# A change to a kernel

A Trainium2 kernel in Tile for eight cores. Each change is traced through the code before it is run; then its result is given, and at the end why.

## The reference

~~~python
import numpy as np
import jax
import jax.numpy as jnp
def _softmax(x, axis=-1):
    return jax.nn.softmax(x, axis=axis)
def _gelu(x):
    return jax.nn.gelu(x, approximate=True)
def _silu(x):
    return jax.nn.silu(x)
def _sigmoid(x):
    return jax.nn.sigmoid(x)
def _layernorm(x, axis=-1, eps=1e-05):
    m = jnp.mean(x, axis=axis, keepdims=True)
    v = jnp.var(x, axis=axis, keepdims=True)
    return (x - m) / jnp.sqrt(v + eps)
def _scatter_add(tgt, idx, src, axis=0):
    return tgt.at[idx].add(src)
def _segment_sum(src, seg, n):
    return jax.ops.segment_sum(src, seg, n)
kernel_name = 'mk_recurrent_d1_jaxref_r8_c84225'
def setup_float32(seed: int=0):
    np.random.seed(seed)
    _w = jnp.asarray
    def _L0_attn_setup():
        import jax, jax.numpy as jnp
        import numpy as np
        H = 16
        EPS = 1e-12
        def _l2norm(t):
            n = jnp.sqrt(jnp.sum(t * t, axis=-1, keepdims=True))
            return t / jnp.maximum(n, EPS)
        key = jax.random.key(0)
        ks = jax.random.split(key, 7)
        B, L, D = (2, 256, 128)
        s = 0.02
        return {'x': jax.random.normal(ks[0], (B, L, D), dtype=jnp.float32), 'Wq': jax.random.normal(ks[1], (D, D), dtype=jnp.float32) * s, 'Wk': jax.random.normal(ks[2], (D, D), dtype=jnp.float32) * s, 'Wv': jax.random.normal(ks[3], (D, D), dtype=jnp.float32) * s, 'Wo': jax.random.normal(ks[4], (D, D), dtype=jnp.float32) * s, 'Wb': jax.random.normal(ks[5], (D, H), dtype=jnp.float32) * s, 'bb': jnp.zeros((H,), dtype=jnp.float32)}
    _L0_attn_in = _L0_attn_setup()
    def _L0_ffn_setup():
        import jax, jax.numpy as jnp
        import numpy as np
        B, S, D, F, E = (8, 128, 128, 512, 8)
        EPS = 1e-05
        key = jax.random.key(0)
        ks = jax.random.split(key, 4)
        s = 0.02
        return {'input_features': jax.random.normal(ks[0], (B, S, D), jnp.float32), 'centroids': jax.random.normal(ks[1], (E, D), jnp.float32) * 0.1, 'ln_g': jnp.ones((E, D), jnp.float32), 'ln_b': jnp.zeros((E, D), jnp.float32), 'w1': jax.random.normal(ks[2], (E, D, F), jnp.float32) * s, 'b1': jnp.zeros((E, F), jnp.float32), 'w2': jax.random.normal(ks[3], (E, F, D), jnp.float32) * s, 'b2': jnp.zeros((E, D), jnp.float32)}
    _L0_ffn_in = _L0_ffn_setup()
    _d = {'L0_attn_x': _L0_attn_in['x'], 'L0_attn_Wq': _L0_attn_in['Wq'], 'L0_attn_Wk': _L0_attn_in['Wk'], 'L0_attn_Wv': _L0_attn_in['Wv'], 'L0_attn_Wo': _L0_attn_in['Wo'], 'L0_attn_Wb': _L0_attn_in['Wb'], 'L0_attn_bb': _L0_attn_in['bb'], 'L0_ffn_centroids': _L0_ffn_in['centroids'], 'L0_ffn_ln_g': _L0_ffn_in['ln_g'], 'L0_ffn_ln_b': _L0_ffn_in['ln_b'], 'L0_ffn_w1': _L0_ffn_in['w1'], 'L0_ffn_b1': _L0_ffn_in['b1'], 'L0_ffn_w2': _L0_ffn_in['w2'], 'L0_ffn_b2': _L0_ffn_in['b2']}
    _x0 = _d['L0_attn_x']
    _d['L0_attn_x'] = jax.random.normal(jax.random.fold_in(jax.random.key(0), 1), (8, 512, 128), dtype=_x0.dtype)
    del _x0
    return _d
def reference_float32(L0_attn_x, L0_attn_Wq, L0_attn_Wk, L0_attn_Wv, L0_attn_Wo, L0_attn_Wb, L0_attn_bb, L0_ffn_centroids, L0_ffn_ln_g, L0_ffn_ln_b, L0_ffn_w1, L0_ffn_b1, L0_ffn_w2, L0_ffn_b2):
    def _L0_attn_ref(x, Wq, Wk, Wv, Wo, Wb, bb):
        import jax, jax.numpy as jnp
        import numpy as np
        H = 16
        EPS = 1e-12
        def _l2norm(t):
            n = jnp.sqrt(jnp.sum(t * t, axis=-1, keepdims=True))
            return t / jnp.maximum(n, EPS)
        B, L, Dm = x.shape
        Dh = Dm // H
        q = (x @ Wq).reshape(B, L, H, Dh)
        k = (x @ Wk).reshape(B, L, H, Dh)
        v = (x @ Wv).reshape(B, L, H, Dh)
        beta = jax.nn.sigmoid(x @ Wb + bb)
        q = _l2norm(q)
        k = _l2norm(k)
        scores = jnp.einsum('blhd,bthd->bhlt', q, k)
        scores = scores * beta.transpose(0, 2, 1)[:, :, None, :]
        mask = jnp.tril(jnp.ones((L, L), dtype=scores.dtype))
        scores = scores * mask
        out = jnp.einsum('bhlt,bthe->blhe', scores, v).reshape(B, L, Dm)
        return out @ Wo
    def _L0_ffn_ref(input_features, centroids, ln_g, ln_b, w1, b1, w2, b2):
        import jax, jax.numpy as jnp
        import numpy as np
        B, S, D, F, E = (8, 128, 128, 512, 8)
        EPS = 1e-05
        x = input_features.reshape(-1, D)
        aff = jax.lax.stop_gradient(x @ centroids.T)
        eid = jnp.argmax(aff, axis=-1)
        alpha = jax.nn.sigmoid(jnp.sum(x * centroids[eid], axis=-1, keepdims=True))
        mu = jnp.mean(x, axis=-1, keepdims=True)
        var = jnp.mean((x - mu) ** 2, axis=-1, keepdims=True)
        xn = (x - mu) * jax.lax.rsqrt(var + EPS)
        xln = xn * ln_g[eid] + ln_b[eid]
        onehot = jax.nn.one_hot(eid, E, dtype=x.dtype)
        ffn = jnp.zeros_like(x)
        for e in range(E):
            h = jax.nn.relu(xln @ w1[e] + b1[e])
            ffn = ffn + onehot[:, e:e + 1] * (h @ w2[e] + b2[e])
        out = x + alpha * ffn
        return out.reshape(input_features.shape)
    x = L0_attn_x
    xn = _layernorm(x, axis=-1)
    s = _L0_attn_ref(xn, L0_attn_Wq, L0_attn_Wk, L0_attn_Wv, L0_attn_Wo, L0_attn_Wb, L0_attn_bb)
    g = _silu(_L0_ffn_ref(xn, L0_ffn_centroids, L0_ffn_ln_g, L0_ffn_ln_b, L0_ffn_w1, L0_ffn_b1, L0_ffn_w2, L0_ffn_b2))
    x = x + s * g
    return x
_drawn_inputs = setup_float32
def setup_float32(seed=0):
    import zlib
    import numpy as np
    out = dict(_drawn_inputs(seed))
    spreads = {'L0_attn_bb': (0.0, 0.746),
     'L0_ffn_ln_g': (1.0, 0.6),
     'L0_ffn_ln_b': (0.0, 0.8),
     'L0_ffn_b1': (0.0, 0.8),
     'L0_ffn_b2': (0.0, 0.586)}
    factors = {'L0_attn_Wb': 5.661, 'L0_ffn_centroids': 3.4, 'L0_ffn_w1': 6.354, 'L0_ffn_w2': 4.988}
    for name, (base, spread) in spreads.items():
        noise = np.random.default_rng([zlib.crc32(name.encode()), seed]).standard_normal(out[name].shape)
        drawn = base * np.exp(spread * noise) if base else spread * noise
        out[name] = jnp.asarray(drawn.astype(out[name].dtype))
    for name, factor in factors.items():
        out[name] = (out[name] * factor).astype(out[name].dtype)
    return out
def setup_inputs():
    return {k: jnp.asarray(v).astype(jnp.bfloat16) for k, v in setup_float32(0).items()}
def reference(**inputs):
    out = reference_float32(**{k: v.astype(jnp.float32) for k, v in inputs.items()})
    return jax.tree.map(lambda v: v.astype(jnp.bfloat16), out)
~~~

## The kernel

This version passes the check below. Lines that stand in the diff are not repeated here, as marked.

~~~python
import numpy as np
import ml_dtypes
import concourse.bass as bass
from concourse import mybir
# ... lines 5 to 54 stand in the diff
    for k, v in d.items():
        off[k] = (o, v.shape[1])
        o += v.shape[1]
        cols.append(np.asarray(v, dtype=np.float32))
    arr = np.concatenate(cols, axis=1).astype(npdt)
    dram = nc.inline_tensor(arr, name=name)
    t = pool.tile([128, o], dt, name=name + "_sb")
    eng.dma_start(out=t[:], in_=dram[:, :])
    return {k: t[:, a:a + n] for k, (a, n) in off.items()}
def kernel(tc, ins, outs):
    nc = tc.nc
# ... lines 66 to 103 stand in the diff
        cc = sb.tile([8, 128], F32, name="cc")
        V.tensor_scalar(cc[:], cent[:], csum[:], None, op0=ALU.subtract)
# ... lines 106 to 214 stand in the diff
        kt = sb.tile([128, NT, 128], BF, name="kt")
        fm = []
        for n, (src, dst) in enumerate(((pq, qt), (pk, kt))):
            V.tensor_tensor(dst[:].rearrange("p i (h d) -> p (i h) d", d=8), src[:].rearrange("p (a d) -> p a d", d=8),
                            rs[:, n, :].unsqueeze(2).broadcast_to([128, 64, 8]), op=ALU.mult)
            pt = ps(BF)
            for i in range(NT):
                T.transpose(pt[:, i * 128:(i + 1) * 128], dst[:, i, :], C["ident"])
            f = sb.tile([128, 512], BF, name=f"fm{n}")
            S.copy(f[:], pt[:, 0:512])
            fm.append(f)
        qn, kn = fm
        kx = sb.tile([128, 16, 4, 32], BF, name="kx")
        for j in range(4):
            V.tensor_scalar(kx[:, :, j, :], kn[:].rearrange("p (c t) -> p c t", t=32), C["hm4"][:, j:j + 1], None, op0=ALU.mult)
# ... lines 230 to 321 stand in the diff
~~~

## The check

Each version is built for the chip and then run in the instruction-level simulator with its race detector on. The run must end, and the outputs must be finite and agree with the reference within bounds. A version can fail by a data race, a semaphore race, a deadlock, NaN or inf, wrong values, a read of memory that it has not written, or a refusal by the build. The simulator fills memory that was never written with NaN and refuses most reads of bytes that still belong to an earlier tile. Tile gives a tile its slot at its first write; tiles of one tag take their slots in the order in which the code first writes them, while other ready work may be reordered; a deadlock over slots is found when the kernel is built.

## Change 1, to the kernel above

~~~diff
--- before.py
+++ after.py
@@ -5,50 +5,33 @@
 F32 = mybir.dt.float32
 BF = mybir.dt.bfloat16
 FH = mybir.dt.float16
+I32 = mybir.dt.int32
+I16 = mybir.dt.int16
 ALU = mybir.AluOpType
 ACT = mybir.ActivationFunctionType
 AX = mybir.AxisListType
 EPS = 1e-5
 NT = 4
 NE = 8
-CAP = 128
 def input_shard_spec():
     return {"L0_attn_x": (("core_a", "core_b", "hbm"), None, None)}
 def _consts():
     p = np.arange(128)
     bf = {}
     bf["ident"] = np.eye(128)
-    bf["bones"] = (p[:, None] // 8 == p[None, :] // 8)
-    bf["triu"] = (p[:, None] <= p[None, :])
-    bf["ones"] = np.ones((128, 128))
-    bf["causal"] = (p[:, None] % 32 <= np.arange(32)[None, :])
-    bf["smask"] = ((p[:, None] // 8) % 4 == np.arange(32)[None, :] // 8)
-    bf["vmask"] = (p[:, None] // 32 == (p[None, :] // 8) % 4)
-    bsel = np.zeros((128, 4, 128))
-    for c in range(4):
-        bsel[c, c, :] = 1
-    bf["bsel"] = bsel.reshape(128, 512)
-    e16 = np.zeros((128, 128))
-    for h in range(16):
-        e16[h, h * 8:h * 8 + 8] = 1
-    bf["e16"] = e16
-    rep = np.zeros((128, 4, 128))
-    for r in range(4):
-        rep[:, r, :] = p[:, None] == 32 * r + p[None, :] % 32
-    bf["rep"] = rep.reshape(128, 512)
+    bf["triu"] = p[:, None] <= p[None, :]
+    bf["row01"] = np.repeat((p[:, None] < 2), 128, axis=1)
+    cb = np.zeros((128, 32))
+    cb[0] = np.tile(512 * (np.arange(8) - 4), 4)
+    cb[1] = -1
+    bf["cbase"] = cb
+    bf["bones"] = p[:, None] // 8 == p[None, :] // 8
+    bf["bones16"] = p[:, None] // 8 == np.arange(16)[None, :]
+    bf["causal"] = p[:, None] % 32 <= np.arange(32)[None, :]
     f32 = {}
-    f32["hm4"] = ((p[:, None] // 8) % 4 == np.arange(4)[None, :])
-    f32["sidx"] = p[:, None] + 128 * np.arange(8)[None, :]
-    f32["rank"] = np.tile(8 - np.arange(8), (128, 4))
-    f32["mh"] = np.full((128, 128), -0.5)
-    keep = np.ones((128, 32, 16))
-    keep[:, :, 0] = 0
-    f32["keep"] = keep.reshape(128, 512)
-    fh = {}
-    fh["identh"] = np.eye(128)
-    fh["onesh"] = np.ones((128, 128))
-    fh["iota"] = np.tile(np.arange(1024), (128, 1))
-    return bf, f32, fh
+    f32["hm4"] = (p[:, None] // 8) % 4 == np.arange(4)[None, :]
+    f32["sidx"] = p[:, None] + 512 * (np.arange(8)[None, :] - 4)
+    return bf, f32
 def _pack(nc, pool, eng, d, dt, npdt, name):
     off, cols = {}, []
     o = 0
@@ -66,38 +49,57 @@
     out = outs[0]
     V, S, G, T = nc.vector, nc.scalar, nc.gpsimd, nc.tensor
     x_d = ins["L0_attn_x"]
+    def after(later, earlier):
+        tc.add_manual_dep(later.ins, earlier.ins.name,
+                          mybir.DependencyInfo(mybir.DependencyClass.NoSync, mybir.DependencyReason.DATA), reason="order")
     with tc.sbuf_pool(name="sb", bufs=1) as sb, tc.psum_pool(name="ps", bufs=8) as pp:
-        def ps(dt=F32, n=512, name="bank"):
-            t = pp.tile([128, 512], F32, tag="bank", name=name) if dt == F32 else pp.tile([128, 1024], dt, tag="bank", name=name)
-            return t
+        def ps(dt=F32, name="bank"):
+            return pp.tile([128, 512 if dt == F32 else 1024], dt, tag="bank", name=name)
         xt = sb.tile([128, NT, 128], BF, name="xt")
-        nc.sync.dma_start(out=xt[:], in_=x_d[0, :, :].rearrange("(i p) d -> p i d", p=128))
-        cb, cf, ch = _consts()
+        nc.sync.dma_start(out=xt[:], in_=x_d[0, :, :].rearrange("(p i) d -> p i d", i=NT))
+        cb, cf = _consts()
         C = _pack(nc, sb, nc.scalar, cb, BF, ml_dtypes.bfloat16, "cbf")
-        C.update(_pack(nc, sb, nc.scalar, cf, F32, np.float32, "cf32"))
-        C.update(_pack(nc, sb, nc.gpsimd, ch, FH, np.float16, "cf16"))
         cent = sb.tile([8, 128], BF, name="cent")
         nc.sync.dma_start(out=cent[:], in_=ins["L0_ffn_centroids"][:, :])
         W = {}
-        for k in ("Wq", "Wk", "Wv", "Wo"):
+        for k, eng in (("Wq", nc.sync), ("Wk", nc.scalar), ("Wv", nc.sync)):
             W[k] = sb.tile([128, 128], BF, name=k)
-            nc.sync.dma_start(out=W[k][:], in_=ins["L0_attn_" + k][:, :])
+            eng.dma_start(out=W[k][:], in_=ins["L0_attn_" + k][:, :])
         wb = sb.tile([128, 16], BF, name="wb")
-        nc.sync.dma_start(out=wb[:], in_=ins["L0_attn_Wb"][:, :])
-        bb = sb.tile([1, 16], BF, name="bb")
-        nc.gpsimd.dma_start(out=bb[:], in_=ins["L0_attn_bb"][:].unsqueeze(0))
+        nc.scalar.dma_start(out=wb[:], in_=ins["L0_attn_Wb"][:, :])
+        C.update(_pack(nc, sb, nc.scalar, cf, F32, np.float32, "cf32"))
+        w1 = [sb.tile([128, 4, 512], BF, name=f"w1_{i}") for i in range(2)]
+        w2 = [sb.tile([128, 4, 4, 128], BF, name=f"w2_{i}") for i in range(2)]
+        for i in range(2):
+            nc.sync.dma_start(out=w1[i][:], in_=ins["L0_ffn_w1"][4 * i:4 * i + 4].rearrange("e d f -> d e f"))
+            nc.sync.dma_start(out=w2[i][:], in_=ins["L0_ffn_w2"][4 * i:4 * i + 4].rearrange("e (p c) d -> p e c d", c=4))
+        W["Wo"] = sb.tile([128, 128], BF, name="Wo")
+        nc.sync.dma_start(out=W["Wo"][:], in_=ins["L0_attn_Wo"][:, :])
         gb = sb.tile([16, 128], BF, name="gb")
-        nc.scalar.dma_start(out=gb[0:8, :], in_=ins["L0_ffn_ln_g"][:, :])
-        nc.scalar.dma_start(out=gb[8:16, :], in_=ins["L0_ffn_ln_b"][:, :])
-        b1 = sb.tile([4, NE, 128], BF, name="b1")
-        nc.scalar.dma_start(out=b1[:], in_=ins["L0_ffn_b1"][:, :].rearrange("e (c f) -> c e f", c=4))
-        b2 = sb.tile([1, NE, 128], BF, name="b2")
-        nc.scalar.dma_start(out=b2[:], in_=ins["L0_ffn_b2"][:, :].unsqueeze(0))
-        w1 = [sb.tile([128, 2, 512], BF, name=f"w1_{i}") for i in range(4)]
-        w2 = [sb.tile([128, 2, 4, 128], BF, name=f"w2_{i}") for i in range(4)]
-        for i in range(4):
-            nc.sync.dma_start(out=w1[i][:], in_=ins["L0_ffn_w1"][2 * i:2 * i + 2].rearrange("e d f -> d e f"))
-            nc.gpsimd.dma_start(out=w2[i][:], in_=ins["L0_ffn_w2"][2 * i:2 * i + 2].rearrange("e (c p) d -> p e c d", p=128))
+        G.dma_start(out=gb[0:8, :], in_=ins["L0_ffn_ln_g"][:, :])
+        G.dma_start(out=gb[8:16, :], in_=ins["L0_ffn_ln_b"][:, :])
+        bb = sb.tile([128, 16], BF, name="bb")
+        G.memset(bb[:], 0.0)
+        G.dma_start(out=bb[0:1, :], in_=ins["L0_attn_bb"][:].unsqueeze(0))
+        iota = sb.tile([128, 8, 128], I16, name="iota")
+        G.iota(iota[:], pattern=[[512, 8], [1, 128]], base=-2048, channel_multiplier=0)
+        rank = sb.tile([128, NT, 8], I32, name="rank")
+        G.iota(rank[:], pattern=[[0, NT], [-1, 8]], base=7, channel_multiplier=0)
+        ones = sb.tile([128, 128], BF, name="ones")
+        V.memset(ones[:], 1.0)
+        onesh = sb.tile([128, 128], FH, name="onesh")
+        V.memset(onesh[:], 1.0)
+        b1 = sb.tile([128, NE, 512], BF, name="b1")
+        b1r = sb.tile([128, NE, 4], F32, name="b1r")
+        b1b = sb.tile([128, NE, 4], BF, name="b1b")
+        G.dma_start(out=b1b[:], in_=ins["L0_ffn_b1"][:, :].rearrange("e (p c) -> p e c", c=4))
+        G.tensor_copy(b1r[:], b1b[:])
+        b2 = sb.tile([128, NE, 128], BF, name="b2")
+        G.memset(b2[:], 0.0)
+        G.dma_start(out=b2[0:1, :, :], in_=ins["L0_ffn_b2"][:, :].unsqueeze(0))
+        zr = sb.tile([128, 4, 224], BF, name="zr")
+        G.memset(zr[:], 0.0)
+        G.tensor_copy(zr[:, :, 96:128], C["ident"].rearrange("p (r t) -> p r t", r=4))
         csum = sb.tile([8, 1], F32, name="csum")
         V.reduce_sum(csum[:], cent[:], axis=AX.X)
         V.tensor_scalar(csum[:], csum[:], 1.0 / 128, None, op0=ALU.mult)
@@ -106,109 +108,106 @@
         chl = sb.tile([8, 2, 128], BF, name="chl")
         V.tensor_copy(chl[:, 0, :], cc[:])
         V.tensor_tensor(chl[:, 1, :], cc[:], chl[:, 0, :], op=ALU.subtract)
+        pxt = ps(BF)
+        for i in range(NT):
+            T.transpose(pxt[:, i * 128:(i + 1) * 128], xt[:, i, :], C["ident"])
+        xT = sb.tile([128, 512], BF, name="xT")
+        S.copy(xT[:], pxt[:, 0:512])
         pc = ps(BF)
         T.transpose(pc[:, 0:8], chl[:, 0, :], C["ident"][0:8, 0:8])
         T.transpose(pc[:, 8:16], chl[:, 1, :], C["ident"][0:8, 0:8])
+        T.transpose(pc[:, 16:32], gb[:, :], C["ident"][0:16, 0:16])
         cT = sb.tile([128, 16], BF, name="cT")
         V.tensor_copy(cT[:], pc[:, 0:16])
-        pg = ps(BF)
-        T.transpose(pg[:, 0:16], gb[:, :], C["ident"][0:16, 0:16])
         gbT = sb.tile([128, 16], F32, name="gbT")
-        V.tensor_copy(gbT[:], pg[:, 0:16])
-        pxt = ps(BF)
-        for i in range(NT):
-            T.transpose(pxt[:, i * 128:(i + 1) * 128], xt[:, i, :], C["ident"])
-        xT = sb.tile([128, 512], BF, name="xT")
-        S.copy(xT[:], pxt[:, 0:512])
+        V.tensor_copy(gbT[:], pc[:, 16:32])
+        pa = ps()
+        for i in range(NT):
+            T.matmul(pa[:, i * 8:i * 8 + 8], xT[:, i * 128:(i + 1) * 128], cT[:, 0:8], start=True, stop=False)
+            T.matmul(pa[:, i * 8:i * 8 + 8], xT[:, i * 128:(i + 1) * 128], cT[:, 8:16], start=False, stop=True)
+        key = sb.tile([128, NT, 8], F32, name="key")
+        V.scalar_tensor_tensor(key[:].bitcast(I32), pa[:, 0:32].bitcast(I32).rearrange("p (i e) -> p i e", e=8), -8, rank[:],
+                               op0=ALU.bitwise_and, op1=ALU.bitwise_or)
+        amax = sb.tile([128, NT], F32, name="amax")
+        V.reduce_max(amax[:], key[:], axis=AX.X)
+        oh = sb.tile([128, NT, 8], BF, name="oh")
+        V.tensor_tensor(oh[:], key[:], amax[:].unsqueeze(2).broadcast_to([128, NT, 8]), op=ALU.is_equal)
+        ohf = oh[:].rearrange("p i e -> p (i e)")
+        pcum = ps()
+        T.matmul(pcum[:, 0:32], C["row01"], C["cbase"], start=True, stop=True, skip_group_check=True)
+        T.matmul(pcum[:, 0:32], C["triu"], ohf, start=False, stop=True, skip_group_check=True)
+        for k in range(1, NT):
+            T.matmul(pcum[:, 8 * k:32], ones[:], ohf[:, 0:32 - 8 * k], start=False, stop=True, skip_group_check=True)
+        tmp = sb.tile([128, NT, 8], F32, name="tmp")
+        V.tensor_tensor(tmp[:], pcum[:, 0:32].rearrange("p (i e) -> p i e", e=8), oh[:], op=ALU.mult)
+        slot = sb.tile([128, NT], F32, name="slot")
+        V.reduce_sum(slot[:], tmp[:], axis=AX.X)
         st = sb.tile([128, NT, 6], F32, name="st")
         mv = sb.tile([128, NT, 2], F32, name="mv")
         for i in range(NT):
             V.bn_stats(st[:, i, :], xt[:, i, :])
+        for i in range(NT):
             V.bn_aggr(mv[:, i, :], st[:, i, :])
-        rstd = sb.tile([128, NT], F32, name="rstd")
-        G.tensor_scalar(rstd[:], mv[:, :, 1], EPS, None, op0=ALU.add)
-        G.tensor_tensor(rstd[:], rstd[:], C["mh"][:, 0:NT], op=ALU.pow)
+        t8 = sb.tile([128, 2, NT], F32, name="t8")
+        V.tensor_scalar(t8[:, 0, :], mv[:, :, 1], EPS, None, op0=ALU.add)
+        V.tensor_scalar(t8[:, 1, :], mv[:, :, 1], 1.0 + EPS, EPS * EPS, op0=ALU.mult, op1=ALU.add)
+        sd = sb.tile([128, 2, NT], F32, name="sd")
+        S.activation(sd[:], t8[:], ACT.Sqrt)
+        rr = sb.tile([128, 2, NT], F32, name="rr")
+        V.reciprocal(rr[:], sd[:])
+        rat = sb.tile([128, NT], F32, name="rat")
+        V.tensor_tensor(rat[:], sd[:, 0, :], rr[:, 1, :], op=ALU.mult)
         xn = sb.tile([128, NT, 128], BF, name="xn")
         for i in range(NT):
-            V.tensor_scalar(xn[:, i, :], xt[:, i, :], mv[:, i, 0:1], rstd[:, i:i + 1], op0=ALU.subtract, op1=ALU.mult)
+            V.tensor_scalar(xn[:, i, :], xt[:, i, :], mv[:, i, 0:1], rr[:, 0, i:i + 1], op0=ALU.subtract, op1=ALU.mult)
         pxn = ps(BF)
         for i in range(NT):
             T.transpose(pxn[:, i * 128:(i + 1) * 128], xn[:, i, :], C["ident"])
         xnT = sb.tile([128, 512], BF, name="xnT")
-        V.tensor_copy(xnT[:], pxn[:, 0:512])
-        sc2 = sb.tile([128, NT], F32, name="sc2")
-        G.tensor_tensor(sc2[:], rstd[:], rstd[:], op=ALU.mult)
-        G.tensor_tensor(sc2[:], sc2[:], mv[:, :, 1], op=ALU.mult)
-        G.tensor_scalar(sc2[:], sc2[:], EPS, None, op0=ALU.add)
-        G.tensor_tensor(sc2[:], sc2[:], C["mh"][:, 0:NT], op=ALU.pow)
-        G.tensor_tensor(sc2[:], sc2[:], rstd[:], op=ALU.mult)
-        xn2 = sb.tile([128, NT, 128], BF, name="xn2")
-        for i in range(NT):
-            V.tensor_scalar(xn2[:, i, :], xt[:, i, :], mv[:, i, 0:1], sc2[:, i:i + 1], op0=ALU.subtract, op1=ALU.mult)
-        pa = ps()
-        for i in range(NT):
-            T.matmul(pa[:, i * 8:i * 8 + 8], xT[:, i * 128:(i + 1) * 128], cT[:, 0:8], start=True, stop=False)
-            T.matmul(pa[:, i * 8:i * 8 + 8], xT[:, i * 128:(i + 1) * 128], cT[:, 8:16], start=False, stop=True)
-        aff = pa[:, 0:32].rearrange("p (i e) -> p i e", e=8)
-        amax = sb.tile([128, NT], F32, name="amax")
-        V.reduce_max(amax[:], aff, axis=AX.X)
-        cand = sb.tile([128, NT, 8], F32, name="cand")
-        V.tensor_tensor(cand[:], aff, amax[:].unsqueeze(2).broadcast_to([128, NT, 8]), op=ALU.is_ge)
-        V.tensor_tensor(cand[:], cand[:], C["rank"].rearrange("p (i e) -> p i e", e=8), op=ALU.mult)
-        cmax = sb.tile([128, NT], F32, name="cmax")
-        V.reduce_max(cmax[:], cand[:], axis=AX.X)
-        oh = sb.tile([128, NT, 8], BF, name="oh")
-        V.tensor_tensor(oh[:], cand[:], cmax[:].unsqueeze(2).broadcast_to([128, NT, 8]), op=ALU.is_ge)
-        ohf = oh[:].rearrange("p i e -> p (i e)")
-        pcum = ps()
-        T.matmul(pcum[:, 0:32], C["triu"], ohf, start=True, stop=True, skip_group_check=True)
-        for k in range(1, NT):
-            T.matmul(pcum[:, 8 * k:32], C["ones"], ohf[:, 0:32 - 8 * k], start=False, stop=True, skip_group_check=True)
-        pos = sb.tile([128, NT], F32, name="pos")
-        tmp = sb.tile([128, NT, 8], F32, name="tmp")
-        V.tensor_tensor(tmp[:], pcum[:, 0:32].rearrange("p (i e) -> p i e", e=8), oh[:], op=ALU.mult)
-        V.reduce_sum(pos[:], tmp[:], axis=AX.X)
-        slot = sb.tile([128, NT], F32, name="slot")
-        V.tensor_scalar(slot[:], cmax[:], -128.0, 1023.0, op0=ALU.mult, op1=ALU.add)
-        V.tensor_tensor(slot[:], slot[:], pos[:], op=ALU.add)
-        ovf = sb.tile([128, NT], F32, name="ovf")
-        V.tensor_scalar(ovf[:], pos[:], CAP + 0.5, 2048.0, op0=ALU.is_ge, op1=ALU.mult)
-        V.tensor_tensor(slot[:], slot[:], ovf[:], op=ALU.add)
+        S.copy(xnT[:].rearrange("p (t i) -> p i t", i=NT), pxn[:, 0:512].rearrange("p (i t) -> p i t", i=NT))
         P = sb.tile([128, NT, 1024], BF, name="P")
         for i in range(NT):
-            V.tensor_scalar(P[:, i, :], C["iota"], slot[:, i:i + 1], None, op0=ALU.is_equal)
-        alpha = sb.tile([128, NT], F32, name="alpha")
-        V.tensor_tensor(alpha[:], amax[:], rstd[:], op=ALU.mult)
-        S.activation(alpha[:], alpha[:], ACT.Sigmoid)
+            V.tensor_scalar(P[:, i, :], iota[:].rearrange("p e s -> p (e s)"), slot[:, i:i + 1], rat[:, i:i + 1], op0=ALU.is_equal, op1=ALU.mult)
         dg = sb.tile([128, NT, 128], FH, name="dg")
         for i in range(NT):
-            V.tensor_scalar(dg[:, i, :], C["identh"], slot[:, i:i + 1], None, op0=ALU.mult)
+            G.tensor_scalar(dg[:, i, :], C["ident"], slot[:, i:i + 1], None, op0=ALU.mult)
         pr = ps()
-        T.matmul(pr[:], C["onesh"], dg[:].rearrange("p i t -> p (i t)"), start=True, stop=True)
+        T.matmul(pr[:], onesh[:], dg[:].rearrange("p i t -> p (i t)"), start=True, stop=True)
         srow = sb.tile([128, 512], FH, name="srow")
         S.copy(srow[:], pr[:])
         PT = sb.tile([128, NE, 512], BF, name="PT")
         for e in range(NE):
-            V.tensor_scalar(PT[:, e, :], srow[:], C["sidx"][:, e:e + 1], None, op0=ALU.is_equal)
+            eng = G if e >= 4 else V
+            eng.tensor_scalar(PT[:, e, :], srow[:], C["sidx"][:, e:e + 1], None, op0=ALU.is_equal)
+        fq, fk = ps(), ps()
+        T.matmul(fq[:], W["Wq"][:], xnT[:], start=True, stop=True)
+        T.matmul(fk[:], W["Wk"][:], xnT[:], start=True, stop=True)
+        sq = sb.tile([128, 2, 512], BF, name="sq")
+        S.activation(sq[:, 0, :], fq[:], ACT.Square)
+        S.activation(sq[:, 1, :], fk[:], ACT.Square)
         pq, pk, pv, pb = ps(), ps(), ps(), ps()
         for i in range(NT):
             lx = xnT[:, i * 128:(i + 1) * 128]
             T.matmul(pq[:, i * 128:(i + 1) * 128], lx, W["Wq"][:], start=True, stop=True)
             T.matmul(pk[:, i * 128:(i + 1) * 128], lx, W["Wk"][:], start=True, stop=True)
+            T.matmul(pv[:, i * 128:(i + 1) * 128], lx, W["Wv"][:], start=True, stop=True)
             T.matmul(pb[:, i * 16:(i + 1) * 16], lx, wb[:], start=True, stop=False)
-            T.matmul(pb[:, i * 16:(i + 1) * 16], C["ones"][0:1, :], bb[:], start=False, stop=True)
-        for i in range(NT):
-            T.matmul(pv[:, i * 128:(i + 1) * 128], xnT[:, i * 128:(i + 1) * 128], W["Wv"][:], start=True, stop=True)
+            T.matmul(pb[:, i * 16:(i + 1) * 16], C["row01"], bb[:], start=False, stop=True)
+        pss = ps()
+        for n in range(2):
+            for i in range(NT):
+                o_ = (n * NT + i) * 16
+                T.matmul(pss[:, o_:o_ + 16], sq[:, n, i * 128:(i + 1) * 128], C["bones16"], start=True, stop=True)
         rs = sb.tile([128, 2, 64], F32, name="rs")
-        for n, src in enumerate((pq, pk)):
-            sq = sb.tile([128, 512], F32, name=f"sq{n}")
-            S.activation(sq[:], src[:], ACT.Square)
-            V.reduce_sum(rs[:, n, :], sq[:].rearrange("p (a d) -> p a d", d=8), axis=AX.X)
-        G.tensor_scalar(rs[:], rs[:], 1e-24, None, op0=ALU.max)
-        G.tensor_tensor(rs[:], rs[:], C["mh"].rearrange("p (n a) -> p n a", n=2), op=ALU.pow)
+        V.tensor_scalar(rs[:], pss[:, 0:128].rearrange("p (n a) -> p n a", n=2), 1e-24, None, op0=ALU.max)
+        sq_i = S.activation(rs[:], rs[:], ACT.Sqrt)
+        V.reciprocal(rs[:], rs[:])
         bs = sb.tile([128, 64], F32, name="bs")
-        S.activation(bs[:], pb[:, 0:64], ACT.Sigmoid)
-        G.tensor_tensor(rs[:, 1, :], rs[:, 1, :], bs[:], op=ALU.mult)
+        after(S.activation(bs[:], pb[:, 0:64], ACT.Sigmoid), sq_i)
+        alpha = sb.tile([128, NT], F32, name="alpha")
+        V.tensor_tensor(alpha[:], amax[:], rr[:, 0, :], op=ALU.mult)
+        after(S.activation(alpha[:], alpha[:], ACT.Sigmoid), sq_i)
+        V.tensor_tensor(rs[:, 1, :], rs[:, 1, :], bs[:], op=ALU.mult)
         vt = sb.tile([128, NT, 128], BF, name="vt")
         S.copy(vt[:].rearrange("p i d -> p (i d)"), pv[:])
         qt = sb.tile([128, NT, 128], BF, name="qt")
@@ -230,92 +229,108 @@
         vx = sb.tile([128, 16, 128], BF, name="vx")
         for r in range(4):
             pvx = ps()
-            T.matmul(pvx[:], C["rep"][:, r * 128:(r + 1) * 128], vt[:].rearrange("p i d -> p (i d)"), start=True, stop=True)
-            V.tensor_tensor(vx[:].rearrange("p (i r) d -> p i r d", r=4)[:, :, r, :], pvx[:].rearrange("p (i d) -> p i d", i=4), C["vmask"].unsqueeze(1).broadcast_to([128, 4, 128]), op=ALU.mult)
-        kvm = sb.tile([128, 32, 16], F32, name="kvm")
-        for r in range(4):
-            pkv = ps()
-            for i in range(NT):
-                for g in range(4):
-                    T.matmul(pkv[32 * g:32 * g + 32, i * 32:(i + 1) * 32], kt[32 * r:32 * r + 32, i, 32 * g:32 * g + 32],
-                             vt[32 * r:32 * r + 32, i, 32 * g:32 * g + 32], start=True, stop=True, tile_position=(32 * r, 32 * g))
-            V.tensor_tensor(kvm[:].rearrange("p d (i r) -> p i d r", r=4)[:, :, :, r], pkv[:, 0:128].rearrange("p (i d) -> p i d", i=4),
-                            C["smask"].unsqueeze(1).broadcast_to([128, 4, 32]), op=ALU.mult)
-        sps = sb.tile([128, 32, 16], F32, name="sps")
-        V.tensor_tensor_scan(sps[:].rearrange("p d c -> p (d c)"), C["keep"], kvm[:].rearrange("p d c -> p (d c)"), 0.0, op0=ALU.mult, op1=ALU.add)
-        sf = sb.tile([128, 15, 128], BF, name="sf")
-        G.memset(sf[:], 0.0)
+            for j in range(4):
+                T.matmul(pvx[:].rearrange("p (a j d) -> p a j d", j=4, d=8)[:, :, j, :], zr[:, r, 96 - 32 * j:224 - 32 * j],
+                         vt[:].rearrange("p i (g j d) -> p (i g) j d", j=4, d=8)[:, :, j, :], start=True, stop=True)
+            S.copy(vx[:].rearrange("p (i r) d -> p i r d", r=4)[:, :, r, :], pvx[:].rearrange("p (i d) -> p i d", i=4))
+        sf = sb.tile([128, 8, 128], BF, name="sf")
+        banks = [ps(), ps()]
+        for s in range(1, 8):
+            dst = banks[s // 4][:, (s % 4) * 128:(s % 4) * 128 + 128]
+            full = s // 2
+            for i in range(full):
+                T.matmul(dst, kt[:, i, :], vt[:, i, :], start=(i == 0 and s in (2, 4)), stop=True, skip_group_check=True)
+        for s in range(1, 8, 2):
+            dst = banks[s // 4][:, (s % 4) * 128:(s % 4) * 128 + 128]
+            T.matmul(dst, kt[0:64, s // 2, :], vt[0:64, s // 2, :], start=False, stop=True, skip_group_check=True)
+        for b in range(2):
+            lo = 1 if b == 0 else 0
+            V.tensor_tensor(sf[:, 4 * b + lo:4 * b + 4, :], banks[b][:].rearrange("p (s d) -> p s d", s=4)[:, lo:4, :],
+                            C["bones"].unsqueeze(1).broadcast_to([128, 4 - lo, 128]), op=ALU.mult)
+        sm = sb.tile([128, 4, 16, 32], BF, name="sm")
+        so = sb.tile([128, 4, 8, 32], BF, name="so")
         for g in range(4):
-            G.tensor_copy(sf[32 * g:32 * g + 32, :, 32 * g:32 * g + 32], sps[32 * g:32 * g + 32, :, 0:15].rearrange("p d c -> p c d"))
-        sm = sb.tile([128, 4, 16, 32], BF, name="sm")
-        for g in range(4):
+            rows = slice(32 * g, 32 * g + 32)
             psc = ps()
             for c in range(16):
-                T.matmul(psc[:, c * 32:(c + 1) * 32], kx[32 * g:32 * g + 32, c, :, :], qn[32 * g:32 * g + 32, c * 32:(c + 1) * 32],
+                T.matmul(psc[:, c * 32:(c + 1) * 32], kx[rows, c, :, :], qn[rows, c * 32:(c + 1) * 32],
                          start=True, stop=True, tile_position=(32 * g, 0))
             V.tensor_tensor(sm[:, g, :, :], psc[:].rearrange("p (c l) -> p c l", c=16), C["causal"].unsqueeze(1).broadcast_to([128, 16, 32]), op=ALU.mult)
+        for g in range(4):
+            rows = slice(32 * g, 32 * g + 32)
+            pso = ps()
+            for b in range(8):
+                T.matmul(pso[:, b * 32:(b + 1) * 32], kx[rows, 2 * b, :, :], qn[rows, b * 64 + 32:b * 64 + 64],
+                         start=True, stop=True, tile_position=(32 * g, 0))
+            S.copy(so[:, g, :, :].rearrange("p b l -> p (b l)"), pso[:, 0:256])
         po = ps()
+        for s in range(1, 8):
+            T.matmul(po[:, s * 64:(s + 1) * 64], sf[:, s, :], qn[:, s * 64:(s + 1) * 64], start=(s == 1), stop=True, skip_group_check=True)
         for c in range(16):
-            if c:
-                T.matmul(po[:, c * 32:(c + 1) * 32], sf[:, c - 1, :], qn[:, c * 32:(c + 1) * 32], start=True, stop=False, skip_group_check=True)
             for g in range(4):
                 T.matmul(po[32 * g:32 * g + 32, c * 32:(c + 1) * 32], vx[:, c, 32 * g:32 * g + 32], sm[:, g, c, :],
-                         start=(c == 0), stop=True, tile_position=(0, 32 * g), skip_group_check=True)
+                         start=False, stop=True, tile_position=(0, 32 * g), skip_group_check=True)
+        for b in range(8):
+            for g in range(4):
+                T.matmul(po[32 * g:32 * g + 32, b * 64 + 32:b * 64 + 64], vx[:, 2 * b, 32 * g:32 * g + 32], so[:, g, b, :],
+                         start=False, stop=True, tile_position=(0, 32 * g), skip_group_check=True)
         oT = sb.tile([128, 512], BF, name="oT")
         S.copy(oT[:], po[:])
         pS = ps()
         for i in range(NT):
-            T.matmul(pS[:, i * 128:(i + 1) * 128], oT[:, i * 128:(i + 1) * 128], W["Wo"][:], start=True, stop=True)
+            T.matmul(pS[:, i * 128:(i + 1) * 128], oT[:].rearrange("p (t i) -> p i t", i=NT)[:, i, :], W["Wo"][:], start=True, stop=True)
+        sv = sb.tile([128, 512], BF, name="sv")
+        S.copy(sv[:], pS[:])
         xg = sb.tile([128, NE, 128], BF, name="xg")
         h = sb.tile([128, NE, 512], BF, name="h")
         o = sb.tile([128, NE, 128], BF, name="o")
-        pgx = None
-        for e in range(NE):
-            if e % 4 == 0:
-                pgx = ps()
-                for i in range(NT):
-                    T.matmul(pgx[:], xn2[:, i, :], P[:, i, e * 128:e * 128 + 512], start=(i == 0), stop=(i == NT - 1))
-            src = pgx[:, (e % 4) * 128:(e % 4) * 128 + 128]
-            if e % 2 == 0:
-                S.activation(xg[:, e, :], src, ACT.Identity, bias=gbT[:, 8 + e:9 + e], scale=gbT[:, e:e + 1])
-            else:
-                V.tensor_scalar(xg[:, e, :], src, gbT[:, e:e + 1], gbT[:, 8 + e:9 + e], op0=ALU.mult, op1=ALU.add)
+        for q in range(2):
+            pgx = ps()
+            for i in range(NT):
+                T.matmul(pgx[:], xn[:, i, :], P[:, i, q * 512:q * 512 + 512], start=(i == 0), stop=(i == NT - 1))
+            for e in range(4 * q, 4 * q + 4):
+                src = pgx[:, (e % 4) * 128:(e % 4) * 128 + 128]
+                if q == 0:
+                    S.activation(xg[:, e, :], src, ACT.Identity, bias=gbT[:, 8 + e:9 + e], scale=gbT[:, e:e + 1])
+                else:
+                    V.tensor_scalar(xg[:, e, :], src, gbT[:, e:e + 1], gbT[:, 8 + e:9 + e], op0=ALU.mult, op1=ALU.add)
+        pf = ps()
         for e in range(NE):
             ph = ps()
-            T.matmul(ph[:], b1[:, e, :], C["bsel"][0:4, :], start=True, stop=False, skip_group_check=True)
             for c in range(4):
-                T.matmul(ph[:, c * 128:(c + 1) * 128], w1[e // 2][:, e % 2, c * 128:(c + 1) * 128], xg[:, e, :], start=False, stop=True, skip_group_check=True)
-            if e % 2 == 0:
-                S.activation(h[:, e, :], ph[:], ACT.Relu)
-            else:
-                V.tensor_scalar(h[:, e, :], ph[:], 0.0, None, op0=ALU.max)
+                T.matmul(ph[:, c * 128:(c + 1) * 128], w1[e // 4][:, e % 4, :].rearrange("d (f c) -> d c f", c=4)[:, c, :], xg[:, e, :], start=True, stop=True)
+            for c in range(4):
+                sl = slice(c * 128, (c + 1) * 128)
+                if e % 2 == 0:
+                    S.activation(h[:, e, sl], ph[:, sl], ACT.Relu, bias=b1r[:, e, c:c + 1])
+                else:
+                    V.tensor_scalar(h[:, e, sl], ph[:, sl], b1r[:, e, c:c + 1], 0.0, op0=ALU.add, op1=ALU.max)
             po2 = ps()
-            T.matmul(po2[:, 0:128], C["ones"][0:1, :], b2[:, e, :], start=True, stop=False)
+            T.matmul(po2[:, 0:128], C["row01"], b2[:, e, :], start=True, stop=False)
             for c in range(4):
-                T.matmul(po2[:, 0:128], h[:, e, c * 128:(c + 1) * 128], w2[e // 2][:, e % 2, c, :], start=False, stop=(c == 3))
+                T.matmul(po2[:, 0:128], h[:, e, c * 128:(c + 1) * 128], w2[e // 4][:, e % 4, c, :], start=False, stop=(c == 3))
             if e % 2 == 0:
                 V.tensor_copy(o[:, e, :], po2[:, 0:128])
             else:
                 S.copy(o[:, e, :], po2[:, 0:128])
-        pf = ps()
-        for i in range(NT):
-            for e in range(NE):
-                T.matmul(pf[:, i * 128:(i + 1) * 128], PT[:, e, i * 128:(i + 1) * 128], o[:, e, :], start=(e == 0), stop=(e == NE - 1))
-        z = sb.tile([128, NT, 128], F32, name="z")
-        for i in range(NT):
-            V.scalar_tensor_tensor(z[:, i, :], pf[:, i * 128:(i + 1) * 128], alpha[:, i:i + 1], xn[:, i, :], op0=ALU.mult, op1=ALU.add)
-        zf = z[:].rearrange("p i d -> p (i d)")
-        sg = sb.tile([128, 512], F32, name="sg")
-        S.activation(sg[:], zf, ACT.Sigmoid)
-        V.tensor_tensor(sg[:], sg[:], zf, op=ALU.mult)
-        V.tensor_tensor(sg[:], sg[:], pS[:], op=ALU.mult)
-        mine = sb.tile([128, 512], BF, name="mine")
-        V.tensor_tensor(mine[:], sg[:], xt[:].rearrange("p i d -> p (i d)"), op=ALU.add)
+            for i in range(NT):
+                T.matmul(pf[:, i * 128:(i + 1) * 128], PT[:, e, i * 128:(i + 1) * 128], o[:, e, :], start=(e == 0 and i == 0), stop=True, skip_group_check=True)
+        z = sb.tile([128, NT, 128], BF, name="z")
+        sg = sb.tile([128, NT, 128], BF, name="sg")
+        mine = sb.tile([128, NT, 128], BF, name="mine")
+        for q in range(2):
+            hs = slice(2 * q, 2 * q + 2)
+            for i in range(2 * q, 2 * q + 2):
+                V.scalar_tensor_tensor(z[:, i, :], pf[:, i * 128:(i + 1) * 128], alpha[:, i:i + 1], xn[:, i, :], op0=ALU.mult, op1=ALU.add)
+            S.activation(sg[:, hs, :], z[:, hs, :], ACT.Sigmoid)
+            V.tensor_tensor(z[:, hs, :], z[:, hs, :], sv[:].rearrange("p (i d) -> p i d", i=NT)[:, hs, :], op=ALU.mult)
+            V.tensor_tensor(z[:, hs, :], z[:, hs, :], sg[:, hs, :], op=ALU.mult)
+            V.tensor_tensor(mine[:, hs, :], z[:, hs, :], xt[:, hs, :], op=ALU.add)
         every = sb.tile([128, 8, 512], BF, name="every")
         with tc.collective(replica_groups=[list(range(8))], shared_outs=[every[:]], sems=1) as cc_:
             (recv,) = cc_.sems
-            inc = cc_.remote_dma_broadcast_einops(every[:], mine[:], remote_sem=recv, repeat="R p f -> S p R f")
+            inc = cc_.remote_dma_broadcast_einops(every[:], mine[:].rearrange("p i d -> p (i d)"), remote_sem=recv, repeat="R p f -> S p R f")
             cc_.wait_inc(recv, inc, acquire=[every[:]])
         for r in range(8):
             eng = nc.sync if r % 2 == 0 else nc.scalar
-            eng.dma_start(out=out[r].rearrange("(i p) d -> p i d", p=128), in_=every[:, r, :].rearrange("p (i d) -> p i d", i=NT))
+            eng.dma_start(out=out[r].rearrange("(p i) d -> p i d", i=NT), in_=every[:, r, :].rearrange("p (i d) -> p i d", i=NT))
~~~

### Trace

1. Inventory, in diff order.
 - Constants: `ident`, `triu`, `row01`, `cbase`, `bones`, `bones16`, `causal` in bf16; `hm4`, `sidx` in fp32; the fp16 pack goes.
 - Loads: x and out become `(p i) d`; w1/w2 in two tiles; bb and b2 zero-padded; `b1b` loaded; `iota`, `rank`, `ones`, `onesh`, `zr`, `b1r` made on chip; `b1` declared.
 - Routing: integer key, offset slots, `rat` folded into P, Sqrt plus reciprocal for pow.
 - Projections: `fq`, `fk`, `pss`; `after` edges.
 - Attention: `vx` by shifted identities, 64-token states in two banks, `so`, `po` with one start.
 - FFN: bias in the evacuation, interleaved hidden units, `pf` accumulated across experts.
 - Tail: halves, bf16 `z`, 3-D `mine`.

2. Names. Every remaining `C[...]` is ident, triu, row01, cbase, bones, bones16, causal, hm4 or sidx, all packed. `C["hm4"]` in the kept lines is served by the `C.update`. `b1` has no writer, but no reader either: the FFN reads `b1r`, filled from `b1b`. Nothing reads unwritten bytes here.

3. Does the token layout stay consistent? `xt[p,i]` is token 4p+i. `xnT` is written through `"p (t i) -> p i t"`, so column 4t+i is token 4t+i, in sequence. Then `lx` for i=0 holds tokens 0..127 and for i=3 tokens 384..511, so q, k, v are in sequence blocks. At the end `oT` with `"p (t i) -> p i t"` at i picks tokens 4t+i, giving `pS` in xt's layout, and the out DMA uses the same `(p i) d`. Closed.

4. Routing key. `V.scalar_tensor_tensor(key[:].bitcast(I32), ...bitwise_and, ...bitwise_or)` clears three low bits and inserts 7-e. All operands are 4-byte; only `pa` is in PSUM. The Trainium skill's page on DVE scalar operands and raw-bit mode says an immediate is then a raw 32-bit pattern and AND/OR are exact; how the builder packs -8 is not printed, but an integer literal beside int32 operands is the natural form. The eight keys have different low bits, so `is_equal` against the maximum gives exactly one hit. For a negative maximum the order changes only between near-equal values. `amax` moves by about 1e-6 relative.

5. Slots. `row01` has ones in rows 0 and 1, and `cbase` rows 0 and 1 hold 512(e-4) and -1; all are exact in bf16, and their product is 512(e-4)-1. `triu` adds an inclusive count, then k=1..3 add the earlier blocks. The first token of expert 0 gets -2049+1 = -2048, and `iota` at e=0, s=0 is -2048. Expert 7 starts at 1536, and iota ends at 1663. A position of 128 or more lies in 128..511 above the base and matches nothing, which keeps the old dropping. In fp16, `dg` holds integers of magnitude at most 2048, exact; `sidx` is p+512(e-4), the same numbering. Columns of PT are (i t), as `pf` reads them.

6. Scales. `rr[:,0]` is 1/sqrt(var+eps); `t8[:,1]` is var(1+eps)+eps². The old `sc2` is rstd/sqrt(var·rstd²+eps) = 1/sqrt(var+eps(var+eps)), the same. `rat` times `xn` gives that factor; in bf16 `rat` is about 1. Both pointer scalars in P are fp32, so they share a dtype, as two in one instruction must.

7. Norms. `fq` is [feature, token]; its squares against `bones16` give [token, head] at (n·4+i)·16: 0, then 64 for n=1, i=0, last 112. `rs` [128,2,64] matches. Clamping at 1e-24 before Sqrt equals clamping the norm at 1e-12. `row01` times `bb`: only row 0 of `bb` is nonzero after the memset and the overlapping DMA, which Tile orders, so bb counts once.

8. Could `after` make a cycle? `sq_i` needs `pss`; `bs` needs `pb`; `alpha` needs `amax` and `rr`. Neither Sigmoid feeds `sq_i`, nor the reverse, so an edge in either direction leaves the graph acyclic.

9. vx. For j=0 the slice of `zr` is 96:224, for j=3 it is 0:128, within 224. Column 96+t of block r is one at k=32r+t, so output row 32j+t takes token 32r+t, columns of head j only. Four j with start=True write disjoint columns and finish at once; a cleared bit does not erase data. All 512 columns are written, with zeros elsewhere in the rows. This equals the old vmask product.

10. State banks: is a start missing? s=1 has full=0. s=2, i=0 starts bank 0, clearing the whole bank's bits. s=3 writes columns 384:512 without start and overwrites. s=4, i=0 starts bank 1, i=1 adds; s=7 takes i=0..2. Then s=1 writes 128:256 from `kt[0:64, 0]` onto clear bits, and s=3, 5, 7 add a half block. The PSUM page of the Trainium skill states the zero region is the full 2 KiB bank for the written quadrants, and M=128 covers all four. Columns 0:128 of bank 0 stay unwritten; `lo = 1` skips them, and `sf[:, 0]` is never read since `po` starts at s=1.

11. `po`. s=1 starts, clearing all quadrants; s=2..7 overwrite; c=0 and c=1 overwrite columns 0:64 on clear bits; c≥2 add. `so` covers queries 32..63 of each 64 against the chunk 2b, in b·64+32: for b=0 columns 32:64, already set by c=1, so it adds. Could c=0 run before the s=1 start? Its inputs may be ready sooner. Tile tracks accesses of a tile by bank and keeps two TensorE instructions in queue order, so the start stays first. Row tiles: all these use K=128 at column tiles, and `psc`/`pso` give each row tile its own bank. The K=64 products share rows 0..63 with the K=128 ones, so they cannot run as a disjoint row tile.

12. FFN. Chunk c of w1 takes hidden units 4f+c; `b1b` is `(p c)`, so `b1r[:, e, c]` is bias 4p+c; w2 puts 4p+c at partition p, index c. They agree. `h` slices are written fully. In `pf`, e=0, i=0 starts, i=1..3 overwrite clear bits, e=1..7 add.

13. Bank slots, eight. First writes run pxt, pc, pa, pcum, pxn, pr, fq, fk, pq, pk, pv, pb, pss, two pt, four pvx, two banks, psc, pso, po, pS, pgx, pgx, ph0, po2_0, pf, ph1. Through `pss` the held ones are pq, pk, pv, pb, pss: five. `pf` is written third in the loop and held to the end, one bank. Every release needs only earlier tiles, so no slot cycle.

14. Engine rules. GpSimd touches iota, memset, dg, PT for e≥4, copies: all SBUF. The DMAs on G do not cast. Tail: `z` is overwritten after `sg` reads it, a tracked hazard; `z·sv·sg+xt` is the reference product. bf16 rounding of these is small.

15. Weighing. No fault was found. The riskiest new access is the unstarted writes to `po` columns 0:64, closed by `start=(s == 1)` over the whole bank and queue order. Residual doubt lies in builder acceptance of the bitwise immediate and int16 iota. The forecast is a pass.

Verdict before the run: it passes the check (chance of passing: 83 in 100).

### Result

The version passed the check.

## Why change 1 passed

A near version gave wrong values:

~~~text
AssertionError: relative error 6.143753e-01 > 2e-2
assert 0.614375298859512 < 0.02
~~~

From that version to this one:

~~~diff
--- before.py
+++ after.py
@@ -240,8 +240,8 @@
             full = s // 2
             for i in range(full):
-                T.matmul(dst, kt[:, i, :], vt[:, i, :], start=(i == 0), stop=(i == full - 1 and s % 2 == 0), skip_group_check=True)
+                T.matmul(dst, kt[:, i, :], vt[:, i, :], start=(i == 0 and s in (2, 4)), stop=True, skip_group_check=True)
         for s in range(1, 8, 2):
             dst = banks[s // 4][:, (s % 4) * 128:(s % 4) * 128 + 128]
-            T.matmul(dst, kt[0:64, s // 2, :], vt[0:64, s // 2, :], start=(s == 1), stop=True, skip_group_check=True)
+            T.matmul(dst, kt[0:64, s // 2, :], vt[0:64, s // 2, :], start=False, stop=True, skip_group_check=True)
         for b in range(2):
             lo = 1 if b == 0 else 0
@@ -266,9 +266,9 @@
         po = ps()
         for s in range(1, 8):
-            T.matmul(po[:, s * 64:(s + 1) * 64], sf[:, s, :], qn[:, s * 64:(s + 1) * 64], start=True, stop=True, skip_group_check=True)
+            T.matmul(po[:, s * 64:(s + 1) * 64], sf[:, s, :], qn[:, s * 64:(s + 1) * 64], start=(s == 1), stop=True, skip_group_check=True)
         for c in range(16):
             for g in range(4):
                 T.matmul(po[32 * g:32 * g + 32, c * 32:(c + 1) * 32], vx[:, c, 32 * g:32 * g + 32], sm[:, g, c, :],
-                         start=(c < 2), stop=True, tile_position=(0, 32 * g), skip_group_check=True)
+                         start=False, stop=True, tile_position=(0, 32 * g), skip_group_check=True)
         for b in range(8):
             for g in range(4):
@@ -315,5 +315,5 @@
                 S.copy(o[:, e, :], po2[:, 0:128])
             for i in range(NT):
-                T.matmul(pf[:, i * 128:(i + 1) * 128], PT[:, e, i * 128:(i + 1) * 128], o[:, e, :], start=(e == 0), stop=(e == NE - 1), skip_group_check=True)
+                T.matmul(pf[:, i * 128:(i + 1) * 128], PT[:, e, i * 128:(i + 1) * 128], o[:, e, :], start=(e == 0 and i == 0), stop=True, skip_group_check=True)
         z = sb.tile([128, NT, 128], BF, name="z")
         sg = sb.tile([128, NT, 128], BF, name="sg")
~~~

The risk is several accumulation groups sharing one PSUM bank. The rule is from the PSUM skill page: a start clears the written-bits of the whole 2 KiB bank on the quadrants it writes, data untouched; a matmul without start then adds where the bit is set and overwrites where it is clear.

The passing lines start once per bank before anything that must later be added to. `start=(i == 0 and s in (2, 4))` opens each of the two state banks, and the half-block products with `start=False` come last. `start=(s == 1)` is the only start in `po`. `start=(e == 0 and i == 0)` is the only one in `pf`.

The near version started per column range. In `pf`, at e=0, the starts for i=1, 2, 3 cleared the bits of earlier ranges, so at e=1 the ranges i=0..2 were overwritten and expert 0's sum was lost there; only i=3 kept it. In `po`, the starts of s=2..7 had already cleared the bits of columns 64:448, and `start=(c < 2)` in the quadrant of each g cleared the rest, 448:512, so the next product on columns 64:512 replaced the `sf` state term. In the first state bank, s=1 started after s=3, so s=3's half block replaced its full block; in the second, the starts of s=6 and s=7 came after s=5, so s=5's half block replaced its two full blocks.

The message, relative error 6.143753e-01, fits these lost sums; it does not divide the error among the three places. Each alone: not run.

The trace in hindsight. The forecast was right. Steps 10, 11 and 12 decided it: they followed the single start per bank through the state banks, `po` and `pf`, the very lines that differ from the near version.

Step 13 is false in "banks, psc, pso, po, pS": the loops run `for g in range(4)`, so four psc and then four pso are written, eight tiles in all, not one of each. Step 13 is also false in "Every release needs only earlier tiles": `pq` and `pk` are released through `rs`, which needs the later `pss`; `pb` waits for `pss` too, since `after` puts its Sigmoid behind `sq_i`; and `pf` is held until the `ph` and `po2` tiles of the later experts are done. Its conclusion that there is no slot cycle stands: `pq` to `pss` hold five of the eight slots and `pf` holds one, and each psc and pso is released by one evacuation that needs no later bank.

Step 4 rested on a guess about how -8 is packed. The result settles that doubt and the acceptance of the int16 `iota` by the build and simulator; a run on a chip: not run.

To carry over. When several accumulation groups share a PSUM bank, list every start in issue order and check that none comes between a group's first product and its last in the same bank and quadrants.
